# A change to a kernel

A Trainium2 kernel in raw Bass. Each change is traced through the code before it is run; then its result is given, and at the end why.

## The inputs

From the reference program:

~~~python
kernel_name = 'mk_macaron_d1_jaxref_r8_e3f896'
~~~

The reference program's inputs, by name, type and shape:

~~~text
L0_attn_x: float32 [1, 2048, 128]
L0_attn_wq: float32 [128, 128]
L0_attn_bq: float32 [128]
L0_attn_wk: float32 [128, 128]
L0_attn_bk: float32 [128]
L0_attn_wv: float32 [128, 128]
L0_attn_bv: float32 [128]
L0_attn_wo: float32 [128, 128]
L0_attn_bo: float32 [128]
L0_ffn_W_fc: float32 [512, 128]
L0_ffn_ln_w: float32 [512]
L0_ffn_ln_b: float32 [512]
L0_ffn_W_proj: float32 [128, 512]
~~~

## The kernel

This version passes the check below.

~~~python
from contextlib import ExitStack
import numpy as np
import concourse.bass as bass
from concourse import mybir
F32 = mybir.dt.float32
BF16 = mybir.dt.bfloat16
ALU = mybir.AluOpType
ACT = mybir.ActivationFunctionType
AX = mybir.AxisListType
P = 128
S = 2048
D = 128
H = 512
NH = 16
HD = D // NH
NT = S // P
CT = 4
NC = NT // CT
CS = CT * P
KH = H // P
LN_EPS = 1e-5
ABS_EPS = 1e-6
Q_PART = (0, 1, 0, 1, 2, 0)
K_PART = (0, 1, 1, 0, 0, 2)
HR = 64
R_QK = len(Q_PART) * HD
R_ALL = R_QK + 3
PAIRS = NH // 2
SCALE = float(1.0 / np.sqrt(np.float32(HD)))
TURNS = 2 * PAIRS // 2
VW = 2 * HD
VCOLS = NH * VW + 32 - VW
A_STEP = CT * NC
B_STEP = 2 * NT
QH = CS // 2
PV_LAG = 2
LEAD = 25
PRING = 16
NG = NC * PAIRS
UNITS = NG * A_STEP
CUT_AT = 2
REC_AT = 6
OUT_AT = 2
ROW_DMAS = 4
OD_DMAS = 4
LATE = {(NG - 2, 23): ("O", 0), (NG - 2, 27): ("O", 1), (NG - 2, 31): ("O", 2),
        (NG - 1, 7): ("F", 0), (NG - 1, 15): ("F", 1), (NG - 1, 23): ("F", 2)}
QSTEPS = 12
K_CUT = (9, 12)
WARM = 10
SETUP_V = 9
W_DMAS = 11
C_TILE = CT
C_TWO = 2
C_EXP = 3
C_ONE = 1
C_RING = PRING // 2
def rope_tables():
    inv = (1.0 / 10000.0 ** (np.arange(0, HD, 2, dtype=np.float32) / np.float32(HD))).astype(np.float32)
    ang = (np.arange(S, dtype=np.float32)[:, None] * inv[None, :]).astype(np.float32).astype(np.float64)
    cos = np.concatenate([np.cos(ang), np.cos(ang)], 1)
    sin = np.concatenate([-np.sin(ang), np.sin(ang)], 1)
    both = np.stack([cos, sin], 0).astype(np.float32)
    return np.ascontiguousarray(both.reshape(2, NT, P, HD).transpose(2, 0, 1, 3))
def macaron(nc, x, wq, bq, wk, bk, wv, bv, wo, bo, w_fc, ln_w, ln_b, w_proj, out):
    rope_dram = nc.inline_tensor(rope_tables(), name="rope_tables").ap()
    with ExitStack() as ctx:
        def sb(name, shape, dt=F32):
            return ctx.enter_context(nc.sbuf_tensor(name, shape, dt))
        def sem(name):
            return ctx.enter_context(nc.semaphore(name))
        ps = ctx.enter_context(nc.psum_tensor("ps", [P, 8, 512], F32))
        psb = ps[:, :, :].bitcast(BF16)
        FC, TP = 0, 7
        PR = (6, 4)
        TR = (4, 5, 6)
        A0, EXP, PO = 0, (4, 5, 7), 6
        X = sb("X", [P, NT, D])
        X1 = sb("X1", [P, NT, D])
        X2 = sb("X2", [P, NT, D])
        Y = X1
        XB = sb("XB", [P, NT, D])
        ring = sb("ring", [P, PRING, CS])
        hid = ring[:, 0:KH, :]
        sq = ring[:, KH:2 * KH, :]
        sqsum = ring[:, 2 * KH:3 * KH - 1, :]
        XT = ring[:, 3 * KH - 1, :]
        xn = sb("xn", [P, CT, D])
        st = sb("st", [P, NT, 6])
        mv = sb("mv", [P, NT, 2])
        ve = sb("ve", [P, NT])
        rs = sb("rs", [P, NT])
        mean2 = sb("mean2", [P, CT])
        msq4 = sb("msq4", [P, CT])
        var4 = sb("var4", [P, CT])
        rsh = sb("rsh", [P, CT])
        eps = sb("eps", [P, CT])
        half_neg = sb("half_neg", [P, CT])
        ident = sb("ident", [P, P])
        identb = sb("identb", [P, P], BF16)
        ones = sb("ones", [P, P])
        wfc_n = sb("wfc_n", [P, KH, D])
        wpj_n = sb("wpj_n", [P, H])
        tern = sb("tern", [P, 2, H], BF16)
        below = sb("below", [P, 2, H], BF16)
        asum = sb("asum", [P, 2])
        gam = sb("gam", [P, 2])
        thr = sb("thr", [P, 2])
        nthr = sb("nthr", [P, 2])
        WfcT = sb("WfcT", [P, H])
        WpT = sb("WpT", [P, KH, D])
        WpS = sb("WpS", [P, KH, D])
        wbar = sb("wbar", [P, D])
        WpC = sb("WpC", [P, KH, D + 1])
        lnw = sb("lnw", [P, KH])
        lnb = sb("lnb", [P, KH])
        lnbB = sb("lnbB", [P, KH, P])
        halfb = sb("halfb", [P, D])
        w_n = sb("w_n", [P, 4, D])
        WT = sb("WT", [P, 4, D])
        biasB = sb("biasB", [P, 4, D])
        rope = sb("rope", [P, 2, NT, HD])
        qk = ring[:, 4:6, :].rearrange("p n (t d) -> p n t d", t=CT)
        qc = X[:, 0:2 * CT, :].rearrange("p (n t) d -> p n t d", n=2)
        qs = X[:, 2 * CT:4 * CT, :].rearrange("p (n t) d -> p n t d", n=2)
        terms = sb("terms", [P, 2, CT, NH, HR], BF16)
        KT = sb("KT", [P, PAIRS, S], BF16)
        QT = sb("QT", [P, PAIRS, S], BF16)
        XF = QT[:, 0:2, :].rearrange("p j n -> p (j n)").bitcast(F32)
        OT = X[:, :, :].rearrange("p t d -> p (t d)")
        late_rows = terms[:, :, :, :, :].rearrange("p n t h r -> p (n t h r)").bitcast(F32)
        OD = late_rows[:, 0:4 * CS].rearrange("p (c s n) -> p c s n", c=2, s=2)
        xl = late_rows[:, 4 * CS:8 * CS].rearrange("p (c t d) -> p c t d", c=NC, t=CT)
        Vx = sb("Vx", [P, NT, VCOLS])
        mh = sb("mh", [P, 2, 2, CT, NC])
        top = sb("top", [P, 2 * CT])
        cuts = sb("cuts", [P, 2, 2 * CT])
        zeros = sb("zeros", [P, 2 * CT])
        warm_in = sb("warm_in", [P, H], BF16)
        table = sb("table", [P, 2])
        mp = sb("mp", [P, 2, 32], BF16)
        mrow = sb("mrow", [P, 2, 32], BF16)
        outT = sb("outT", [P, 2, QH])
        wo_n = sb("wo_n", [P, D])
        x_in = sem("x_in")
        w_in = sem("w_in")
        wf_in = sem("wf_in")
        ident0 = sem("ident0")
        consts = sem("consts")
        setup_v = sem("setup_v")
        setup_p = sem("setup_p")
        ln_mv = sem("ln_mv")
        ln_ve = sem("ln_ve")
        ln_rs = sem("ln_rs")
        xn_ready = sem("xn_ready")
        xt_done = sem("xt_done")
        xt_ready = sem("xt_ready")
        fc_ready = sem("fc_ready")
        h_ready = sem("h_ready")
        sq_ready = sem("sq_ready")
        hid_used = sem("hid_used")
        h_var = sem("h_var")
        h_rs = sem("h_rs")
        pr_ready = sem("pr_ready")
        x1_ready = sem("x1_ready")
        xb_ready = sem("xb_ready")
        qkv_ready = sem("qkv_ready")
        qk_ev = sem("qk_ev")
        q_step = sem("q_step")
        sin_ready = sem("sin_ready")
        terms_k = sem("terms_k")
        terms_q = sem("terms_q")
        t_done = sem("t_done")
        t_ev = sem("t_ev")
        v_set = sem("v_set")
        m_in = [[sem(f"m_in{h}_{j}") for j in range(PAIRS)] for h in range(2)]
        a_ready = sem("a_ready")
        a_free = sem("a_free")
        b_ready = sem("b_ready")
        p_ready = sem("p_ready")
        pv_done = sem("pv_done")
        po_free = sem("po_free")
        m_step = sem("m_step")
        top_ready = sem("top_ready")
        mp_ready = sem("mp_ready")
        rows_ready = sem("rows_ready")
        o_out = [[sem(f"o_out{h}_{x}") for x in range(2)] for h in range(2)]
        od_rec = sem("od_rec")
        ot_ready = sem("ot_ready")
        turned = sem("turned")
        taken = sem("taken")
        o_ready = sem("o_ready")
        y_ready = sem("y_ready")
        y_out = sem("y_out")
        block = ctx.enter_context(nc.Block())
        def row_slots(h, j, c, a):
            to = QT[HR * h + R_QK:HR * h + R_ALL, j, c * CS:(c + 1) * CS]
            return to.rearrange("r (q a n) -> r q a n", q=CT, a=4)[:, :, a, :]
        def sum_rows(h, kind, half, g):
            j, c = g % PAIRS, g // PAIRS
            r, to = 64 * h + 32 * half + HD * kind, 64 * h + HD * j
            return (OD[to:to + HD, c % 2, kind, half * QH:(half + 1) * QH], outT[r:r + HD, g % 2, :])
        def late_tiles(bank):
            return ps[:, bank, :].rearrange("p (t d) -> p t d", t=CT)
        def o_tiles(c):
            return late_tiles(A0 + c if c < NC - 1 else FC)
        def f_tiles(c):
            return late_tiles((A0 + 3, A0, A0 + 1, FC + 1)[c])
        def chunk(t, c):
            return t[:, bass.ds(c * CT, CT), :]
        @block.sync
        def _(sp):
            sp.dma_start(wfc_n[:, :, :], w_fc.rearrange("(k p) d -> p k d", p=P)).then_inc(wf_in, 16)
            sp.dma_start(wpj_n[:, :], w_proj).then_inc(wf_in, 16)
            sp.dma_start(X[:, :, :], x.rearrange("a (t p) d -> p (a t) d", p=P)).then_inc(x_in, 16)
            def rows(g):
                j, c = g % PAIRS, g // PAIRS
                sp.wait_ge(rows_ready, g + 1)
                for a in range(4):
                    sp.dma_start(row_slots(0, j, c, a), mrow[32 * a:32 * a + 3 * CT, g % 2, :])\
                        .then_inc(m_in[0][j], 16)
            def sums(g):
                sp.wait_ge(po_free, g + C_ONE + 1)
                if g >= 2 * PAIRS and g % PAIRS == 0:
                    sp.wait_ge(ot_ready, g // PAIRS - 1)
                for kind in range(2):
                    for half in range(2):
                        to, at = sum_rows(0, kind, half, g)
                        sp.dma_start(to, at).then_inc(o_out[0][g % 2], 16)
            rows(0)
            for g in range(NG):
                if g:
                    sums(g - 1)
                if g + 1 < NG:
                    rows(g + 1)
            sums(NG - 1)
            for c in range(NC):
                sp.wait_ge(y_ready, c + 1)
                sp.dma_start(out.rearrange("a (t p) d -> p (a t) d", p=P)[:, c * CT:(c + 1) * CT, :],
                             chunk(Y, c)).then_inc(y_out, 16)
            sp.wait_ge(y_out, 16 * NC)
        @block.gpsimd
        def _(pool):
            g = nc.gpsimd
            for free, credit in ((xt_done, C_ONE), (xt_ready, C_ONE), (h_ready, C_TILE), (pr_ready, C_ONE),
                                 (sq_ready, C_ONE), (hid_used, C_ONE),
                                 (x1_ready, C_TWO), (qk_ev, C_TILE), (terms_k, C_ONE), (terms_q, C_ONE),
                                 (t_done, TURNS), (t_ev, C_EXP), (p_ready, C_EXP), (pv_done, C_RING),
                                 (po_free, C_ONE)):
                pool.sem_inc(free, credit)
            g.memset(ident[:, :], 0.0)
            g.memset(identb[:, :], 0.0)
            g.memset(mp[:, :, :], 0.0).then_inc(ident0, 1)
            pool.wait_ge(ident0, 1)
            g.affine_select(out=ident[:, :], in_=ident[:, :], compare_op=ALU.not_equal, fill=1.0, base=0,
                            pattern=[[-1, P]], channel_multiplier=1)
            g.affine_select(out=identb[:, :], in_=identb[:, :], compare_op=ALU.not_equal, fill=1.0, base=0,
                            pattern=[[-1, P]], channel_multiplier=1)
            g.memset(half_neg[:, :], -0.5)
            g.memset(zeros[:, :], 0.0)
            g.memset(warm_in[:, :], 1.0)
            g.memset(eps[:, :], LN_EPS)
            g.memset(WpC[:, :, D:D + 1], 1.0)
            g.memset(ones[:, :], 1.0).then_inc(consts, 1)
            pool.wait_ge(consts, 1)
            def ln_scale(which, c, b):
                n = c + NC * which + 1
                pool.wait_ge(ln_mv, n)
                t = slice(b * CT, (b + 1) * CT)
                g.tensor_tensor(ve[:, t], mv[:, t, 1], eps[:, :], ALU.add).then_inc(ln_ve, 1)
                pool.wait_ge(ln_ve, n)
                g.tensor_tensor(rs[:, t], ve[:, t], half_neg[:, :], ALU.pow).then_inc(ln_rs, 1)
            def residual(p, c):
                g.tensor_tensor(chunk(XB, c), chunk((X, X2)[p], c),
                                halfb[:, :].unsqueeze(1).broadcast_to([P, CT, D]), ALU.add).then_inc(xb_ready, 1)
            def hidden_scale(p, c):
                pool.wait_ge(h_var, c + p * NC + 1)
                g.tensor_tensor(rsh[:, :], var4[:, :], half_neg[:, :], ALU.pow).then_inc(h_rs, 1)
            for c in range(NC):
                ln_scale(0, c, c)
            g.memset(Vx[:, :, :], 0.0).then_inc(v_set, 1)
            pool.wait_ge(v_set, 1)
            g.memset(Vx[:, :, 0:NH * VW].rearrange("p t (h n) -> p t h n", n=VW)[:, :, :, HD:VW], 1.0)
            g.memset(terms[:, 0, :, :, R_QK:HR], 0.0)
            g.memset(terms[:, 1, :, :, R_QK:HR], 1.0).then_inc(v_set, 1)
            pool.wait_ge(setup_v, SETUP_V)
            with pool.Fori(0, NC - 1) as c:
                residual(0, c)
                hidden_scale(0, c)
            ln_scale(1, 0, 0)
            residual(0, NC - 1)
            hidden_scale(0, NC - 1)
            pool.wait_ge(w_in, 16 * W_DMAS)
            def project_chunk(c, more):
                if more:
                    ln_scale(1, c + 1, 0)
                pool.wait_ge(qk_ev, c * CT + 2 * CT)
                for n in range(2):
                    x4 = qk[:, n, :, :].rearrange("p t (h d) -> p t h d", d=HD)
                    s4 = qs[:, n, :, :].rearrange("p t (h d) -> p t h d", d=HD)
                    sin = rope[:, 1, bass.ds(c * CT, CT), :].unsqueeze(2)
                    half = HD // 2
                    g.tensor_tensor(s4[:, :, :, 0:half], x4[:, :, :, half:HD],
                                    sin[:, :, :, 0:half].broadcast_to([P, CT, NH, half]), ALU.mult)
                    g.tensor_tensor(s4[:, :, :, half:HD], x4[:, :, :, 0:half],
                                    sin[:, :, :, half:HD].broadcast_to([P, CT, NH, half]), ALU.mult)\
                        .then_inc(sin_ready, 1)
                g.tensor_tensor(chunk(X2, c), chunk(X1, c),
                                biasB[:, 3, :].unsqueeze(1).broadcast_to([P, CT, D]), ALU.add).then_inc(xb_ready, 1)
            with pool.Fori(0, NC - 1) as c:
                project_chunk(c, True)
            project_chunk(NC - 1, False)
            MSTEPS = 4
            def cut_max(i):
                done = [0]
                def step(ins):
                    done[0] += 1
                    ins.then_inc(m_step, 1)
                    pool.wait_ge(m_step, i * MSTEPS + done[0])
                def by_head(t):
                    return t.rearrange("p (h q) -> p h q", h=2)
                parts = mp[:, i % 2, 0:2 * 3 * CT].rearrange("p (h r q) -> p h r q", h=2, r=3)
                whole, zero = by_head(top[:, :]), by_head(zeros[:, :])
                left, rest = by_head(cuts[:, 0, :]), by_head(cuts[:, 1, :])
                pool.wait_ge(top_ready, i + 1)
                if i >= 2:
                    pool.wait_ge(rows_ready, i - 1)
                step(g.tensor_tensor(parts[:, :, 0, :], zero, whole, ALU.subtract))
                step(g.tensor_tensor(left, whole, parts[:, :, 0, :], ALU.add))
                step(g.tensor_tensor(parts[:, :, 1, :], zero, left, ALU.subtract))
                step(g.tensor_tensor(rest, left, parts[:, :, 1, :], ALU.add))
                g.tensor_tensor(parts[:, :, 2, :], zero, rest, ALU.subtract).then_inc(mp_ready, 1)
                assert done[0] == MSTEPS
            def rows(i):
                j, c = i % PAIRS, i // PAIRS
                pool.wait_ge(rows_ready, i + 1)
                for a in range(4):
                    g.dma_start(row_slots(1, j, c, a), mrow[32 * a + 3 * CT:32 * a + 6 * CT, i % 2, :])\
                        .then_inc(m_in[1][j], 16)
            def sums(i):
                pool.wait_ge(po_free, i + C_ONE + 1)
                if i >= 2 * PAIRS and i % PAIRS == 0:
                    pool.wait_ge(ot_ready, i // PAIRS - 1)
                for kind in range(2):
                    for half in range(2):
                        to, at = sum_rows(1, kind, half, i)
                        g.dma_start(to, at).then_inc(o_out[1][i % 2], 16)
            def divide(c):
                pool.wait_ge(od_rec, c + 1)
                g.tensor_tensor(OT[:, c * CS:(c + 1) * CS], OD[:, c % 2, 0, :], OD[:, c % 2, 1, :], ALU.mult)\
                    .then_inc(ot_ready, 1)
            pool.wait_ge(t_ev, C_EXP + TURNS * NC)
            cut_max(0)
            rows(0)
            for i in range(NG):
                if i:
                    sums(i - 1)
                if i + 1 < NG:
                    cut_max(i + 1)
                    rows(i + 1)
                if i > PAIRS and i % PAIRS == 2:
                    divide(i // PAIRS - 1)
            for c in range(NC - 1):
                ln_scale(2, c, c)
                residual(1, c)
            sums(NG - 1)
            hidden_scale(1, 0)
            ln_scale(2, NC - 1, NC - 1)
            residual(1, NC - 1)
            hidden_scale(1, 1)
            hidden_scale(1, 2)
            hidden_scale(1, 3)
        @block.vector
        def _(dve):
            v = nc.vector
            def rows_of(src, c, i):
                return src[:, bass.ds(c * CT + i, 1), :].rearrange("p t d -> p (t d)")
            def row_stats(src, c, b):
                for i in range(CT):
                    v.bn_stats(st[:, b * CT + i, :], rows_of(src, c, i))
                dve.drain()
                for i in range(CT):
                    last = v.bn_aggr(mv[:, b * CT + i, :], st[:, b * CT + i, :])
                last.then_inc(ln_mv, 1)
            def norm_rows(which, src, c, b):
                dve.wait_ge(ln_rs, c + NC * which + 1)
                if which < 2:
                    dve.wait_ge(xt_done, c + NC * which + C_ONE)
                for i in range(CT):
                    last = v.tensor_scalar(xl[:, c, i, :] if which == 2 else xn[:, i, :], rows_of(src, c, i), mv[:, b * CT + i, 0:1],
                                           rs[:, b * CT + i:b * CT + i + 1], ALU.subtract, ALU.mult)
                last.then_inc(xn_ready, 1)
            chain = [0]
            def link(ins):
                chain[0] += 1
                ins.then_inc(setup_v, 1)
                dve.wait_ge(setup_v, chain[0])
            dve.wait_ge(wf_in, 32)
            natural = (wfc_n[:, :, :].rearrange("p k d -> p (k d)"), wpj_n[:, :])
            v.tensor_reduce(asum[:, 0:1], natural[0], AX.X, ALU.add, apply_absolute_value=True)
            link(v.tensor_reduce(asum[:, 1:2], natural[1], AX.X, ALU.add, apply_absolute_value=True))
            dve.wait_ge(setup_p, 1)
            link(v.tensor_scalar(gam[:, :], ps[:, TP, 0:2], 1.0 / (H * D), ABS_EPS, ALU.mult, ALU.add))
            v.tensor_scalar(thr[:, :], gam[:, :], 0.5, None, ALU.mult)
            link(v.tensor_scalar(nthr[:, :], gam[:, :], -0.5, None, ALU.mult))
            for n in range(2):
                last = v.tensor_scalar(below[:, n, :], natural[n], nthr[:, n:n + 1], None, ALU.is_lt)
            link(last)
            for n in range(2):
                last = v.scalar_tensor_tensor(tern[:, n, :], natural[n], thr[:, n:n + 1], below[:, n, :],
                                              ALU.is_gt, ALU.subtract)
            link(last)
            dve.wait_ge(x_in, 16)
            row_stats(X, 0, 0)
            dve.wait_ge(setup_p, 2)
            v.tensor_copy(WfcT[:, :], psb[:, TR[0], 0:H])
            link(v.tensor_copy(WpT[:, :, :], psb[:, TR[1], 0:H].rearrange("p (k d) -> p k d", k=KH)))
            row_stats(X, 1, 1)
            norm_rows(0, X, 0, 0)
            dve.wait_ge(w_in, 16 * W_DMAS)
            dve.wait_ge(consts, 1)
            for k in range(KH):
                v.tensor_scalar(WpS[:, k, :], WpT[:, k, :], lnw[:, k:k + 1], None, ALU.mult)
                v.tensor_scalar(lnbB[:, k, :], ones[:, :], lnb[:, k:k + 1], None, ALU.mult)
            link(v.tensor_copy(wo_n[:, :].rearrange("p (h j d) -> p h j d", h=2, j=PAIRS),
                               w_n[:, 3, :].rearrange("p (j h d) -> p h j d", j=PAIRS, h=2)))
            norm_rows(0, X, 1, 1)
            row_stats(X, 2, 2)
            row_stats(X, 3, 3)
            norm_rows(0, X, 2, 2)
            dve.wait_ge(setup_p, 3)
            v.tensor_copy(WT[:, :, :], ps[:, TR[0], :].rearrange("p (n d) -> p n d", n=4))
            v.tensor_scalar(halfb[:, :], ps[:, TR[1], 0:D], 0.5, None, ALU.mult)
            link(v.tensor_scalar(wbar[:, :], ps[:, TR[1], D:2 * D], 1.0 / H, None, ALU.mult))
            link(v.tensor_tensor(WpC[:, :, 0:D], WpS[:, :, :], wbar[:, :].unsqueeze(1).broadcast_to([P, KH, D]),
                                 ALU.subtract))
            assert chain[0] == SETUP_V, chain[0]
            norm_rows(0, X, 3, 3)
            def square(p, c, k):
                dve.wait_ge(h_ready, (c + p * NC) * KH + k + C_TILE + 1)
                v.tensor_tensor(sq[:, k, :], hid[:, k, :], hid[:, k, :], ALU.mult)
            def add_square(k):
                dve.drain()
                return v.tensor_tensor(sqsum[:, k - 1, :], sqsum[:, k - 2, :] if k > 1 else sq[:, 0, :],
                                       sq[:, k, :], ALU.add)
            def results(c):
                return ps[:, PR[c]:PR[c] + 2, 0:2 * (D + 2)].rearrange("p b (t n) -> p b t n", t=2)
            def by_bank(t):
                return t.rearrange("p (b t) -> p b t", b=2)
            def variance(p, c, parity):
                o = results(parity)
                dve.wait_ge(pr_ready, c + p * NC + C_ONE + 1)
                v.tensor_scalar(by_bank(mean2[:, :]), o[:, :, :, D], 2.0 / H, None, ALU.mult)
                v.tensor_scalar(by_bank(var4[:, :]), o[:, :, :, D + 1], 4.0 / H, 4.0 * LN_EPS, ALU.mult, ALU.add)
                dve.drain()
                v.tensor_tensor(msq4[:, :], mean2[:, :], mean2[:, :], ALU.mult)
                dve.drain()
                v.tensor_tensor(var4[:, :], var4[:, :], msq4[:, :], ALU.subtract)
                dve.drain()
                v.tensor_scalar(var4[:, :], var4[:, :], 4.0 * LN_EPS, None, ALU.max).then_inc(h_var, 1)
            def update(p, c, parity):
                o = results(parity)
                dst = (X1, Y)[p]
                dve.wait_ge(xb_ready, c + 2 * p * NC + 1)
                dve.wait_ge(h_rs, c + p * NC + 1)
                for i in range(CT):
                    last = v.scalar_tensor_tensor(rows_of(dst, c, i), o[:, i // 2, i % 2, 0:D],
                                                  rsh[:, i:i + 1], rows_of(XB, c, i), ALU.mult, ALU.add)
                last.then_inc((x1_ready, y_ready)[p], 1)
            def squares(p, c):
                for k in range(KH):
                    square(p, c, k)
                    if k:
                        last = add_square(k)
                last.then_inc(sq_ready, 1)
            def chunk_and_next(p, c, parity):
                square(p, c + 1, 0)
                variance(p, c, parity)
                square(p, c + 1, 1)
                add_square(1)
                square(p, c + 1, 2)
                add_square(2)
                update(p, c, parity)
                square(p, c + 1, 3)
                add_square(3).then_inc(sq_ready, 1)
            squares(0, 0)
            with dve.Fori(0, NC // 2 - 1) as d:
                chunk_and_next(0, 2 * d, 0)
                chunk_and_next(0, 2 * d + 1, 1)
            dve.wait_ge(x1_ready, C_TWO + 1)
            row_stats(X1, 0, 0)
            chunk_and_next(0, NC - 2, 0)
            norm_rows(1, X1, 0, 0)
            variance(0, NC - 1, 1)
            update(0, NC - 1, 1)
            dve.wait_ge(v_set, 2)
            dve.wait_ge(x1_ready, NC + C_TWO)
            def by_head(t, n):
                return t[:, n, :, :].rearrange("p t (h d) -> p (t h) d", d=HD)
            def term(n, r):
                return terms[:, n, :, :, :].rearrange("p t h r -> p (t h) r")[:, :, r * HD:(r + 1) * HD]
            def project_chunk(c, more):
                if more:
                    row_stats(X1, c + 1, 0)
                for i in range(CT):
                    dve.wait_ge(qkv_ready, c * CT + i + 1)
                    v.tensor_tensor(qk[:, :, i, :], ps[:, FC + i, 0:2 * D].rearrange("p (n d) -> p n d", n=2),
                                    biasB[:, 0:2, :], ALU.add)
                    last = v.tensor_tensor(
                        Vx[:, bass.ds(c * CT + i, 1), 0:NH * VW].rearrange("p t (h n) -> p (t h) n", n=VW)[:, :, 0:HD],
                        ps[:, FC + i, 2 * D:3 * D].rearrange("p (h n) -> p h n", n=HD),
                        biasB[:, 2, :].rearrange("p (h n) -> p h n", n=HD), ALU.add)
                    last.then_inc(qk_ev, 1)
                if more:
                    norm_rows(1, X1, c + 1, 0)
                done = [0]
                def step(ins):
                    done[0] += 1
                    ins.then_inc(q_step, 1)
                    return done[0]
                def after(n):
                    dve.wait_ge(q_step, c * QSTEPS + n)
                def cosine(n):
                    return step(v.tensor_tensor(qc[:, n, :, :].rearrange("p t (h d) -> p t h d", d=HD),
                                                qk[:, n, :, :].rearrange("p t (h d) -> p t h d", d=HD),
                                                rope[:, 0, bass.ds(c * CT, CT), :].unsqueeze(2)
                                                .broadcast_to([P, CT, NH, HD]), ALU.mult))
                def rotated(n, cos):
                    after(cos)
                    dve.wait_ge(sin_ready, 2 * c + n + 1)
                    return step(v.tensor_tensor(by_head(qk, n), by_head(qc, n), by_head(qs, n), ALU.add))
                def cut(n, r, whole, ready):
                    after(ready)
                    return step(v.tensor_copy(term(n, r), by_head(whole, n)))
                def rest(n, r, whole, ready):
                    after(ready)
                    return step(v.tensor_tensor(by_head(qc, n), by_head(whole, n), term(n, r), ALU.subtract))
                def last_part(n, r, ready):
                    after(ready)
                    return step(v.tensor_tensor(term(n, r), by_head(qc, n), term(n, 1), ALU.subtract))
                dve.wait_ge(qk_ev, c * CT + 2 * CT)
                cos_q = cosine(0)
                cos_k = cosine(1)
                q = rotated(0, cos_q)
                dve.wait_ge(t_done, c * TURNS + PAIRS // 2)
                q0 = cut(0, 0, qk, q)
                k = rotated(1, cos_k)
                left = rest(0, 0, qk, q0)
                v.tensor_copy(term(0, 2), term(0, 0))
                q1 = cut(0, 1, qc, left)
                v.tensor_copy(term(0, 5), term(0, 0))
                last_part(0, 4, q1)
                v.tensor_copy(term(0, 3), term(0, 1)).then_inc(terms_q, 1)
                dve.wait_ge(t_done, c * TURNS + TURNS)
                k0 = cut(1, 0, qk, k)
                left = rest(1, 0, qk, k0)
                k1 = cut(1, 1, qc, left)
                k2 = last_part(1, 5, k1)
                assert (k0, k2, done[0]) == (*K_CUT, QSTEPS)
            with dve.Fori(0, NC - 1) as c:
                project_chunk(c, True)
            project_chunk(NC - 1, False)
            def row_max(n):
                u = n % A_STEP
                q, kb = u % CT, u // CT
                bank = A0 + 2 * (n % 2)
                dve.wait_ge(a_ready, n + 1)
                v.tensor_reduce(mh[:, n // A_STEP % 2, :, q, kb], ps[:, bank:bank + 2, :], AX.X, ALU.max)\
                    .then_inc(a_free, 1)
            def whole_max(i):
                dve.wait_ge(a_free, (i + 1) * A_STEP)
                if i:
                    dve.wait_ge(mp_ready, i)
                v.tensor_reduce(top[:, :], mh[:, i % 2, :, :, :].rearrange("p h q n -> p (h q) n"), AX.X, ALU.max)\
                    .then_inc(top_ready, 1)
            def max_rows(i):
                dve.wait_ge(mp_ready, i + 1)
                if i >= 2:
                    for h in range(2):
                        dve.wait_ge(m_in[h][(i - 2) % PAIRS], 16 * ROW_DMAS * ((i - 2) // PAIRS + 1))
                v.transpose(mrow[:, i % 2, :], mp[:, i % 2, :]).then_inc(rows_ready, 1)
            def reciprocals(c):
                for h in range(2):
                    for x in range(2):
                        dve.wait_ge(o_out[h][x], 16 * OD_DMAS * (c + 1) * PAIRS // 2)
                v.reciprocal(OD[:, c % 2, 1, :], OD[:, c % 2, 1, :]).then_inc(od_rec, 1)
            for n in range(UNITS):
                row_max(n)
                g, u = n // A_STEP, n % A_STEP
                if u == A_STEP - 1:
                    whole_max(g)
                if g and u == CUT_AT - 1:
                    max_rows(g - 1)
                if g > PAIRS and g % PAIRS == 3 and u == REC_AT:
                    reciprocals(g // PAIRS - 1)
            max_rows(NG - 1)
            def take(c):
                dve.wait_ge(turned, c + 1)
                v.tensor_copy(XF[:, c * CS:(c + 1) * CS].rearrange("p (t d) -> p t d", t=CT), f_tiles(c)).then_inc(taken, 1)
            def output_chunk(c):
                dve.wait_ge(o_ready, c + 1)
                v.tensor_tensor(chunk(X2, c), o_tiles(c), chunk(X2, c), ALU.add).then_inc(x1_ready, 1)
                dve.wait_ge(x1_ready, c + NC + C_TWO + 1)
                row_stats(X2, c, c)
            dve.wait_ge(xb_ready, 2 * NC)
            for c in range(NC - 1):
                output_chunk(c)
            dve.wait_ge(b_ready, (NG - 4) * B_STEP)
            for c in range(NC - 1):
                norm_rows(2, X2, c, c)
                if c:
                    take(c - 1)
            take(NC - 2)
            squares(1, 0)
            reciprocals(NC - 1)
            dve.wait_ge(od_rec, NC)
            v.tensor_tensor(OT[:, (NC - 1) * CS:NC * CS], OD[:, (NC - 1) % 2, 0, :], OD[:, (NC - 1) % 2, 1, :],
                            ALU.mult).then_inc(ot_ready, 1)
            square(1, 1, 0)
            variance(1, 0, 0)
            square(1, 1, 1)
            add_square(1)
            output_chunk(NC - 1)
            square(1, 1, 2)
            add_square(2)
            update(1, 0, 0)
            square(1, 1, 3)
            add_square(3).then_inc(sq_ready, 1)
            norm_rows(2, X2, NC - 1, NC - 1)
            square(1, 2, 0)
            variance(1, 1, 1)
            take(NC - 1)
            square(1, 2, 1)
            add_square(1)
            update(1, 1, 1)
            square(1, 2, 2)
            add_square(2)
            square(1, 2, 3)
            add_square(3).then_inc(sq_ready, 1)
            square(1, 3, 0)
            variance(1, 2, 0)
            square(1, 3, 1)
            add_square(1)
            update(1, 2, 0)
            square(1, 3, 2)
            add_square(2)
            square(1, 3, 3)
            add_square(3).then_inc(sq_ready, 1)
            variance(1, NC - 1, 1)
            update(1, NC - 1, 1)
        @block.scalar
        def _(act):
            a = nc.scalar
            act.dma_start(lnw[:, :], ln_w.rearrange("(k p) -> p k", p=P), allow_slow_non_contiguous=True)\
                .then_inc(w_in, 16)
            act.dma_start(lnb[:, :], ln_b.rearrange("(k p) -> p k", p=P), allow_slow_non_contiguous=True)\
                .then_inc(w_in, 16)
            for n, w in enumerate((wq, wk, wv, wo)):
                act.dma_start(w_n[:, n, :], w).then_inc(w_in, 16)
            for n, b in enumerate((bq, bk, bv, bo)):
                act.dma_start(biasB[:, n, :], b.partition_broadcast(P)).then_inc(w_in, 16)
            act.dma_start(rope[:, :, :, :], rope_dram).then_inc(w_in, 16)
            def take_xt(slot, c, to):
                act.wait_ge(xt_done, c + NC * slot + C_ONE + 1)
                a.copy(to, ps[:, TP, :]).then_inc(xt_ready, 1)
            def gelu(p, c, k):
                act.wait_ge(fc_ready, (c + p * NC) * KH + k + 1)
                a.activation(hid[:, k, :], ps[:, FC + k, :], ACT.Gelu).then_inc(h_ready, 1)
            def take_xf(c):
                take_xt(0, c, XF[:, c * CS:(c + 1) * CS])
            def ffn(p):
                if p == 0:
                    take_xf(0)
                for k in range(KH):
                    gelu(p, 0, k)
                if p == 0:
                    for c in range(1, NC):
                        take_xf(c)
                with act.Fori(1, NC) as c:
                    act.wait_ge(hid_used, c + p * NC + C_ONE)
                    act.wait_ge(sq_ready, c + p * NC + C_ONE)
                    for k in range(KH):
                        gelu(p, c, k)
            act.wait_ge(consts, 1)
            a.activation(table[:, 0:1], half_neg[:, 0:1], ACT.Gelu)
            ffn(0)
            act.wait_ge(v_set, 2)
            def project_chunk(c, more):
                if more:
                    take_xt(1, c + 1, XT)
                tk = terms[:, 1, :, :, :].rearrange("p t h r -> p (t h) r")
                def copy_part(to, r):
                    return a.copy(tk[:, :, to * HD:(to + 1) * HD], tk[:, :, r * HD:(r + 1) * HD])
                act.wait_ge(q_step, c * QSTEPS + K_CUT[0])
                copy_part(3, 0)
                copy_part(4, 0)
                act.wait_ge(q_step, c * QSTEPS + K_CUT[1])
                copy_part(2, 1).then_inc(terms_k, 1)
                for m in range(TURNS):
                    to, e = (QT, KT)[m // 4], m % 4
                    act.wait_ge(t_done, c * TURNS + m + TURNS + 1)
                    a.copy(to[:, 2 * e:2 * e + 2, bass.ds(c * CS, CS)],
                           psb[:, TR[m % 3], :].rearrange("p (j n) -> p j n", j=2)).then_inc(t_ev, 1)
            take_xt(1, 0, XT)
            with act.Fori(0, NC - 1) as c:
                project_chunk(c, True)
            project_chunk(NC - 1, False)
            def exp_tile(g, k):
                n = g * B_STEP + k
                act.wait_ge(b_ready, n + 1)
                if k % 2 == 0:
                    act.wait_ge(pv_done, n // 2 + 1)
                a.activation(ring[:, n % PRING, :], ps[:, EXP[n % C_EXP], :], ACT.Exp, scale=SCALE).then_inc(p_ready, 1)
            def take_out(g):
                act.wait_ge(pv_done, (g + 1) * NT + C_RING)
                if g >= 2:
                    for h in range(2):
                        act.wait_ge(o_out[h][g % 2], 16 * OD_DMAS * (g // 2))
                a.copy(outT[:, g % 2, :], ps[:, PO, 0:QH]).then_inc(po_free, 1)
            for g in range(NG):
                for k in range(B_STEP):
                    exp_tile(g, k)
                    if g and k == OUT_AT:
                        take_out(g - 1)
            take_out(NG - 1)
            ffn(1)
        @block.tensor
        def _(pe):
            t = nc.tensor
            def put_xt(slot, c):
                pe.wait_ge(xn_ready, c + NC * slot + 1)
                pe.wait_ge(xt_ready, c + NC * slot + C_ONE)
                for i in range(CT):
                    last = t.transpose(ps[:, TP, i * P:(i + 1) * P], xn[:, i, :], ident[:, :])
                last.then_inc(xt_done, 1)
            def expand_block(p, c, k):
                pe.wait_ge(h_ready, (c + p * NC) * KH + k + 1)
                t.matmul(ps[:, FC + k, :], WfcT[:, k * P:(k + 1) * P], XF[:, bass.ds(c * CS, CS)],
                         start=True, stop=True).then_inc(fc_ready, 1)
            def expand(p, c):
                for k in range(KH):
                    expand_block(p, c, k)
            def warm(n, bank):
                for _ in range(n):
                    t.matmul(ps[:, bank, 0:H], identb[:, :], warm_in[:, :], start=True, stop=True)
            pe.wait_ge(consts, 1)
            pe.wait_ge(setup_v, 1)
            t.matmul(ps[:, TP, 0:2], ones[:, :], asum[:, :], start=True, stop=True).then_inc(setup_p, 1)
            pe.wait_ge(setup_v, 5)
            for n in range(2):
                for k in range(KH):
                    last = t.transpose(psb[:, TR[n], k * P:(k + 1) * P], tern[:, n, k * P:(k + 1) * P], identb[:, :])
            last.then_inc(setup_p, 1)
            warm(WARM, TR[2])
            def other_weights():
                pe.wait_ge(setup_v, 7)
                pe.wait_ge(w_in, 16 * W_DMAS)
                for n in range(4):
                    t.transpose(ps[:, TR[0], n * P:(n + 1) * P], w_n[:, n, :] if n < 3 else wo_n[:, :], ident[:, :])
                for k in range(KH):
                    t.matmul(ps[:, TR[1], 0:D], lnbB[:, k, :], WpT[:, k, :], start=(k == 0), stop=(k == KH - 1))
                for k in range(KH):
                    last = t.matmul(ps[:, TR[1], D:2 * D], ones[:, :], WpS[:, k, :], start=(k == 0),
                                    stop=(k == KH - 1))
                last.then_inc(setup_p, 1)
            put_xt(0, 0)
            pe.wait_ge(xt_ready, C_ONE + 1)
            expand(0, 0)
            put_xt(0, 1)
            other_weights()
            put_xt(0, 2)
            pe.wait_ge(xt_ready, C_ONE + 2)
            expand(0, 1)
            put_xt(0, 3)
            pe.wait_ge(xt_ready, NC + C_ONE)
            pe.wait_ge(setup_v, SETUP_V)
            def out_tile(i, parity):
                bank = PR[parity] + i // 2
                return ps[:, bank, i % 2 * (D + 2):(i % 2 + 1) * (D + 2)]
            def contract(p, c, parity):
                pe.wait_ge(h_ready, (c + p * NC + 1) * KH + C_TILE)
                if p == 0:
                    pe.wait_ge(x1_ready, c + C_TWO - 1)
                elif c >= 2:
                    pe.wait_ge(y_ready, c - 1)
                for i in range(CT):
                    for k in range(KH):
                        last = t.matmul(out_tile(i, parity)[:, 0:D + 1], hid[:, k, i * P:(i + 1) * P], WpC[:, k, :],
                                        start=(k == 0), stop=(k == KH - 1))
                last.then_inc(hid_used, 1)
            def sum_squares(p, c, parity):
                pe.wait_ge(sq_ready, c + p * NC + C_ONE + 1)
                for i in range(CT):
                    last = t.matmul(out_tile(i, parity)[:, D + 1:D + 2], sqsum[:, KH - 2, i * P:(i + 1) * P],
                                    ones[:, 0:1], start=True, stop=True)
                last.then_inc(pr_ready, 1)
            def both(p, c, parity):
                contract(p, c, parity)
                sum_squares(p, c, parity)
            with pe.Fori(0, NC // 2 - 1) as d:
                both(0, 2 * d, 0)
                expand(0, 2 * d + 2)
                both(0, 2 * d + 1, 1)
                expand(0, 2 * d + 3)
            both(0, NC - 2, 0)
            both(0, NC - 1, 1)
            pe.wait_ge(h_ready, NC * KH + C_TILE)
            def project(c):
                pe.wait_ge(xt_ready, c + NC + C_ONE + 1)
                for i in range(CT):
                    pe.wait_ge(qk_ev, c * CT + i + 1)
                    t.matmul(ps[:, FC + i, 0:3 * D], XT[:, i * P:(i + 1) * P],
                             WT[:, 0:3, :].rearrange("p n d -> p (n d)"), start=True, stop=True).then_inc(qkv_ready, 1)
            def turn_terms(c, m):
                n, e = m // 4, m % 4
                if e == 0:
                    pe.wait_ge((terms_q, terms_k)[n], c + C_ONE + 1)
                pe.wait_ge(t_ev, c * TURNS + (C_EXP if m < 3 else m + 1))
                for j in range(2):
                    for i in range(CT):
                        last = t.transpose(psb[:, TR[m % 3], (j * CT + i) * P:(j * CT + i + 1) * P],
                                           terms[:, n, i, 4 * e + 2 * j:4 * e + 2 * j + 2, :]
                                           .rearrange("p h r -> p (h r)"), identb[:, :])
                last.then_inc(t_done, 1)
            put_xt(1, 0)
            project(0)
            pe.wait_ge(x1_ready, NC + C_TWO)
            with pe.Fori(0, NC - 1) as c:
                put_xt(1, c + 1)
                project(c + 1)
                for m in range(TURNS):
                    turn_terms(c, m)
            def max_mm(m):
                n, x = m // 2, m % 2
                g, u = n // A_STEP, n % A_STEP
                j, c = g % PAIRS, g // PAIRS
                h, q, kb = 1 - x, u % CT, u // CT
                rows = slice(HR * h, HR * h + R_QK)
                if x == 0 and n >= 2:
                    pe.wait_ge(a_free, n - 1)
                at = c * CS + q * P
                mm = t.matmul(ps[:, A0 + 2 * (n % 2) + h, :], QT[rows, j, at:at + P],
                              KT[rows, j, kb * CS:(kb + 1) * CS], start=True, stop=True)
                if x:
                    mm.then_inc(a_ready, 1)
            def exp_mm(g, k):
                kt, h = k // 2, k % 2
                n, j, c = g * B_STEP + k, g % PAIRS, g // PAIRS
                rows = slice(HR * h, HR * h + R_ALL)
                if k == 0:
                    for x in range(2):
                        pe.wait_ge(m_in[x][j], (c + 1) * 16 * ROW_DMAS)
                if n >= C_EXP:
                    pe.wait_ge(p_ready, n + 1)
                t.matmul(ps[:, EXP[n % C_EXP], :], KT[rows, j, kt * P:(kt + 1) * P], QT[rows, j, c * CS:(c + 1) * CS],
                         start=True, stop=True).then_inc(b_ready, 1)
            def pv_tile(n):
                g, kt = n // NT, n % NT
                if kt == 0:
                    pe.wait_ge(po_free, g + C_ONE)
                pe.wait_ge(p_ready, 2 * (n + 1) + C_EXP)
                for h in range(2):
                    col = (2 * (g % PAIRS) + h) * VW
                    for half in range(2):
                        r = 64 * h + 32 * half
                        mm = t.matmul(ps[r:r + 32, PO, 0:QH], Vx[:, kt, col:col + 32],
                                      ring[:, (2 * n + h) % PRING, half * QH:(half + 1) * QH],
                                      start=(kt == 0), stop=(kt == NT - 1))
                mm.then_inc(pv_done, 1)
            def late(kind, c):
                if kind == "O":
                    pe.wait_ge(ot_ready, c + 1)
                    if c < NC - 1:
                        pe.wait_ge(a_free, UNITS)
                    else:
                        pe.wait_ge(h_ready, (c - 2 + NC) * KH + C_TILE + 1)
                    for i in range(CT):
                        at = c * CS + i * P
                        last = t.matmul(o_tiles(c)[:, i, :], OT[:, at:at + P], WT[:, 3, :], start=True, stop=True)
                    last.then_inc(o_ready, 1)
                else:
                    pe.wait_ge(xn_ready, c + 2 * NC + 1)
                    if c == NC - 1:
                        pe.wait_ge(h_ready, (c - 1 + NC) * KH + C_TILE + 2)
                    for i in range(CT):
                        last = t.transpose(f_tiles(c)[:, i, :], xl[:, c, i, :], ident[:, :])
                    last.then_inc(turned, 1)
            for m in range(TURNS):
                turn_terms(NC - 1, m)
                if m == 2:
                    pe.wait_ge(qk_ev, NT + C_TILE)
                    pe.wait_ge(t_ev, TURNS * NC // 2 + C_EXP)
                if m >= 2:
                    for x in range(2):
                        max_mm(2 * (m - 2) + x)
            for m in range(2 * (TURNS - 2), 2 * LEAD):
                if m == A_STEP:
                    pe.wait_ge(t_ev, TURNS * NC + C_EXP)
                max_mm(m)
                if m >= A_STEP and m % 2:
                    warm(1, EXP[1])
            pe.wait_ge(xt_ready, 2 * NC + C_ONE)
            for g in range(NG):
                for k in range(B_STEP):
                    n = g * B_STEP + k
                    exp_mm(g, k)
                    if n + 2 * LEAD < 2 * UNITS:
                        max_mm(n + 2 * LEAD)
                    if k % 2 and n // 2 >= PV_LAG:
                        pv_tile(n // 2 - PV_LAG)
                    if (g, k) in LATE:
                        late(*LATE[g, k])
            for n in range(NG * NT - PV_LAG, NG * NT):
                pv_tile(n)
            pe.wait_ge(taken, NC - 1)
            expand(1, 0)
            pe.wait_ge(p_ready, NG * B_STEP + C_EXP)
            pe.wait_ge(po_free, NG + C_ONE)
            expand(1, 1)
            both(1, 0, 0)
            late("O", NC - 1)
            for k in range(1, KH):
                expand_block(1, 2, k)
            pe.wait_ge(x1_ready, 2 * NC + C_TWO)
            expand_block(1, 2, 0)
            both(1, 1, 1)
            late("F", NC - 1)
            contract(1, 2, 0)
            pe.wait_ge(taken, NC)
            expand(1, 3)
            sum_squares(1, 2, 0)
            both(1, 3, 1)
_INS = ['L0_attn_x', 'L0_attn_wq', 'L0_attn_bq', 'L0_attn_wk', 'L0_attn_bk', 'L0_attn_wv', 'L0_attn_bv',
        'L0_attn_wo', 'L0_attn_bo', 'L0_ffn_W_fc', 'L0_ffn_ln_w', 'L0_ffn_ln_b', 'L0_ffn_W_proj']
_OUTS = [((1, S, D), 'float32')]
def kernel(**inputs):
    import numpy as _np
    import concourse.bacc as _bacc
    from concourse import mybir as _mybir
    from concourse.bass_utils import run_bass_kernel_spmd as _run
    nc = _bacc.Bacc("TRN2", target_bir_lowering=False, num_devices=1)
    arrays, args = {}, []
    for name in _INS:
        a = _np.ascontiguousarray(inputs[name])
        arrays[f"in_{name}_dram"] = a
        args.append(nc.dram_tensor(f"in_{name}_dram", a.shape, _mybir.dt.from_np(a.dtype), kind="ExternalInput").ap())
    for i, (shape, dtype) in enumerate(_OUTS):
        dt = _mybir.dt.from_np(_np.dtype(dtype))
        args.append(nc.dram_tensor(f"out_{i}_dram", shape, dt, kind="ExternalOutput").ap())
    macaron(nc, *args)
    r = _run(nc, [arrays], core_ids=[0])
    return r.results[0]["out_0_dram"]
~~~

## The check

Each version is built for the chip and then run in the instruction-level simulator with its race detector on. The run must end, and the outputs must be finite and agree with the reference within bounds. A version can fail by a data race, a semaphore race, a deadlock, NaN or inf, wrong values, a read of memory that it has not written, or a refusal by the build. The simulator fills memory that was never written with NaN and refuses most reads of bytes that still belong to an earlier tile. The race detector takes semaphore waits and drains, with what follows from them, as order. Queue order serves between TensorE's matmuls and transposes, except in the row-tile case below; on another engine it does not order a compute instruction's write after an earlier compute instruction's read, whatever the distance. It also counts as data races, when nothing orders them, two engines on one PSUM bank and 32-partition quadrant, reads included; two matmuls from different row tiles of one tiling mode into one bank and quadrant; and two Pool instructions in which different Q7 cores both read or both write the same 16 partitions, the cores being counted from each operand's start partition. A wait on an engine's compute instruction covers its earlier compute instructions. Most reads of SBUF or PSUM bytes last written under another tensor's name are refused, padding included.

## Change 1, to the kernel above

~~~diff
--- before.py
+++ after.py
@@ -43,6 +43,9 @@
 OUT_AT = 2
 ROW_DMAS = 4
 OD_DMAS = 4
+WIDE_FROM = (2 * (UNITS - LEAD) + 3) // 4 * 4
+WIDE = 5
+WIDE_OUT_AT = 6
 LATE = {(NG - 2, 23): ("O", 0), (NG - 2, 27): ("O", 1), (NG - 2, 31): ("O", 2),
         (NG - 1, 7): ("F", 0), (NG - 1, 15): ("F", 1), (NG - 1, 23): ("F", 2)}
 QSTEPS = 12
@@ -203,9 +206,14 @@
         def late_tiles(bank):
             return ps[:, bank, :].rearrange("p (t d) -> p t d", t=CT)
         def o_tiles(c):
-            return late_tiles(A0 + c if c < NC - 1 else FC)
+            return late_tiles(A0 + c % 2 if c < NC - 1 else FC)
         def f_tiles(c):
-            return late_tiles((A0 + 3, A0, A0 + 1, FC + 1)[c])
+            return late_tiles((A0 + 1, A0, A0 + 1, FC + 1)[c])
+        def exp_bank(n):
+            if n < WIDE_FROM:
+                return EXP[n % C_EXP]
+            i = (n - WIDE_FROM) % WIDE
+            return EXP[(WIDE_FROM + i) % C_EXP] if i < C_EXP else A0 + i - 1
         def chunk(t, c):
             return t[:, bass.ds(c * CT, CT), :]
         @block.sync
@@ -710,7 +718,7 @@
                 act.wait_ge(b_ready, n + 1)
                 if k % 2 == 0:
                     act.wait_ge(pv_done, n // 2 + 1)
-                a.activation(ring[:, n % PRING, :], ps[:, EXP[n % C_EXP], :], ACT.Exp, scale=SCALE).then_inc(p_ready, 1)
+                a.activation(ring[:, n % PRING, :], ps[:, exp_bank(n), :], ACT.Exp, scale=SCALE).then_inc(p_ready, 1)
             def take_out(g):
                 act.wait_ge(pv_done, (g + 1) * NT + C_RING)
                 if g >= 2:
@@ -720,7 +728,7 @@
             for g in range(NG):
                 for k in range(B_STEP):
                     exp_tile(g, k)
-                    if g and k == OUT_AT:
+                    if g and k == (OUT_AT if g * B_STEP < WIDE_FROM else WIDE_OUT_AT):
                         take_out(g - 1)
             take_out(NG - 1)
             ffn(1)
@@ -850,9 +858,13 @@
                 if k == 0:
                     for x in range(2):
                         pe.wait_ge(m_in[x][j], (c + 1) * 16 * ROW_DMAS)
-                if n >= C_EXP:
+                if n >= WIDE_FROM + WIDE:
+                    pe.wait_ge(p_ready, n - WIDE + 1 + C_EXP)
+                elif n >= WIDE_FROM + C_EXP:
+                    pe.wait_ge(a_free, UNITS)
+                elif n >= C_EXP:
                     pe.wait_ge(p_ready, n + 1)
-                t.matmul(ps[:, EXP[n % C_EXP], :], KT[rows, j, kt * P:(kt + 1) * P], QT[rows, j, c * CS:(c + 1) * CS],
+                t.matmul(ps[:, exp_bank(n), :], KT[rows, j, kt * P:(kt + 1) * P], QT[rows, j, c * CS:(c + 1) * CS],
                          start=True, stop=True).then_inc(b_ready, 1)
             def pv_tile(n):
                 g, kt = n // NT, n % NT
@@ -906,15 +918,22 @@
                     exp_mm(g, k)
                     if n + 2 * LEAD < 2 * UNITS:
                         max_mm(n + 2 * LEAD)
-                    if k % 2 and n // 2 >= PV_LAG:
-                        pv_tile(n // 2 - PV_LAG)
+                    if n < WIDE_FROM:
+                        if k % 2 and n // 2 >= PV_LAG:
+                            pv_tile(n // 2 - PV_LAG)
+                    elif k % 4 == 1:
+                        for b in range(2 if n > WIDE_FROM + 1 else 1):
+                            pv_tile(n // 2 - PV_LAG - (2 if n > WIDE_FROM + 1 else 1) + b)
                     if (g, k) in LATE:
                         late(*LATE[g, k])
-            for n in range(NG * NT - PV_LAG, NG * NT):
+            pe.wait_ge(taken, NC - 1)
+            expand_block(1, 0, 0)
+            expand_block(1, 0, 1)
+            for n in range(NG * NT - PV_LAG - 2, NG * NT):
                 pv_tile(n)
-            pe.wait_ge(taken, NC - 1)
-            expand(1, 0)
             pe.wait_ge(p_ready, NG * B_STEP + C_EXP)
+            expand_block(1, 0, 2)
+            expand_block(1, 0, 3)
             pe.wait_ge(po_free, NG + C_ONE)
             expand(1, 1)
             both(1, 0, 0)
~~~

### Trace

1. Hunks in order.
 - Constants: adds `WIDE_FROM`, `WIDE`, `WIDE_OUT_AT`.
 - Bank maps: `o_tiles` uses `A0 + c % 2`, `f_tiles(0)` moves from bank 3 to bank 1, and `exp_bank` is new.
 - ACT: `exp_tile` reads `exp_bank(n)`; `take_out` moves to k = 6 where `g * B_STEP >= WIDE_FROM`.
 - PE `exp_mm`: new waits on `p_ready` and `a_free`, and new banks.
 - PE main loop: `pv_tile` goes in pairs at `k % 4 == 1`; `pv_done` is touched.
 - PE tail: `expand(1, 0)` is split around the last `pv_tile` calls, whose range starts two earlier.

2. Numbers. NC = 4, PAIRS = 8, NG = 32, A_STEP = 16, UNITS = 512, B_STEP = 32. `WIDE_FROM` = (2*487 + 3)//4*4 = 977//4*4 = 976, which is g = 30, k = 16. There are 1024 exp tiles, so 48 are wide. 976 % 3 = 1, so the wide banks for i = 0..4 are 5, 7, 4, 2, 3.

3. Does a wide `exp_mm` overwrite an unread bank? Tiles 976, 977 and 978 use banks 5, 7 and 4, last used by 973, 974 and 975. `p_ready >= n + 1` with its credit of 3 means tile n-3 is finished, which matches. Tiles 979 and 980 use banks 2 and 3. The last `max_mm` is m = 1023, issued at n = 973, and `pe.wait_ge(a_free, UNITS)` puts every `row_max` read first. From 981, `p_ready >= n - 1` means n-4 exps are done, so tile n-5 is read. The bank rotation closes.

4. Can the new `a_free` wait hang? At n = 979 every `max_mm` has been issued. `max_rows(30)` must have run before n = 960, since `exp_mm` at (30, 0) waits for its rows. What remains on DVE up to `row_max(511)` needs only `a_ready` and earlier Pool work. `a_free` reaches 512, so there is no cycle.

5. `take_out(30)` moved to k = 6 of g = 31, tile 998. `pv_tile(496)` waits `po_free` 32 and falls at n = 1001. Pool's `sums(30)`, then `ln_scale(2, 0, 0)`, then DVE's norm, feed `late("F", 0)` at n = 999. ACT can finish tile 998 and take out without anything later on PE, so this does not hang.

6. The `pv_tile` sequence by hand. At n = 975 (k = 15) the old branch gives 487 - 2 = 485. At n = 977 (k = 17), `n > WIDE_FROM + 1` is false, so one call is made: 488 - 2 - 1 = 485. At n = 981: 490 - 4 = 486, then 487. At n = 985: 488, 489. At n = 1021: 506, 507. The tail gives 508 to 511. Tile 485 is therefore issued twice. It is g = 30, kt = 5, so `start` is False and its contribution is added twice to numerator and denominator. That weights one key tile double for pair 6 of chunk 3: a value error, and one surplus `pv_done`.

7. What does the surplus count do to ring reuse? `exp_tile(n)` asks for `pv_done >= n // 2 + 1`, meant to cover tile n//2 - 8, and now covers one less. However, `b_ready >= n + 1` covers earlier PE instructions. At n = 984 PE has already issued through 487, while the slot needs 484; at n = 1020 it has issued through 505, while 502 is needed. The ring stays ordered.

8. What does it do to `take_out`? For g = 30 the wait is 504, or 496 completions, now reached at tile 494. `exp_mm(998)` follows tiles 494 and 495, issued at n = 997, so ACT's `b_ready` wait for tile 998 covers them. For g = 31 the wait is 520, or 512 completions, reached at tile 510 because 513 are made. Tile 511 follows all exp matmuls, so no `b_ready` wait covers it. ACT's copy from bank 6 and the writes of `pv_tile(511)` are unordered. The Trainium skill's PSUM page says that two engines on one bank and quadrant collide.

9. Are the narrowed `o_tiles` safe? O(0) goes to bank 0 at (30, 23), n = 983; O(1) to bank 1 at n = 987; O(2) again to bank 0 at (30, 31), n = 991. DVE reads bank 0 in `output_chunk(0)`: `v.tensor_tensor(chunk(X2, c), o_tiles(c), ...)`, which increments `x1_ready`. Before O(2), PE waits on `ot_ready >= 3`, from Pool's `divide(2)` at i = 26, and on `a_free >= 512`, from the row maxima before the read. Between n = 983 and 991, PE otherwise waits only on `p_ready`, from ACT, which waits on nothing later from DVE. No wait follows the read of O(0). The matmuls of O(2) and that DVE read on bank 0, all four quadrants, are unordered. In the old map O(2) had bank 2 to itself.

10. `f_tiles`: F(0) in bank 1 waits `xn_ready` 9, which DVE posts after `output_chunk(2)`, so O(1) has been read. F(1) in bank 0 follows the read of O(2) the same way. F(2) reuses bank 1 and waits `xn_ready` 11, posted by the norm of c = 2, which comes after `take(0)` on DVE and so covers it. These close.

11. Tail: `expand_block(1, 0, 0)` and block 1 write banks 0 and 1 after `taken >= 3`. Blocks 2 and 3 use banks 2 and 3 after `p_ready` 1027, when every exp is read. `hid` slots 0 to 3 are written by ACT after `take_out(31)` and after these matmuls, which follow the last `pv_tile` reads on PE. Nothing new opens.

12. Weighing: step 9 is a pair of accesses with no order on any schedule, met near n = 991. Step 8 is a second such pair, later. The doubled tile of step 6 would also spoil values, but these are compared only after the run. No operand is illegal and no cycle was found, so the forecast is a data race first, in PSUM bank 0 between O(2) and DVE's read of O(0).

Verdict before the run: it fails with a data race (chance of passing: 2 in 100).

### Result

The version failed with a data race.

~~~text
PsumBankConflict: PSUM bank conflict (core 0): PE WRITE(ps) and the earlier DVE READ(ps) both use PSUM bank 0, partitions 0-31, and nothing orders them: the earlier instruction is DVE instruction #856 and engine PE is only synchronized with DVE instructions through #853.
Prior Instruction I-2951 : DVE TensorTensor wait:S[o_ready]>=1 out=[dt.float32@X2_set:[[2048, 128], [1, 512]]] in=[dt.float32@ps_set:[[4096, 128], [1, 512]], dt.float32@X2_set:[[2048, 128], [1, 512]]] op=AluOpType.add  update:S[x1_ready]++1
Current Instruction I-12569 :  PE Matmult wait:S[a_free]>=512 out=[dt.float32@ps_set:[[4096, 128], [1, 128]]] in=[dt.float32@WT_set+384:[[512, 128], [1, 128]], dt.float32@X_set+1024:[[2048, 128], [1, 128]]] start_tensor_calc=True stop_tensor_calc=True tile_size=(128, 128) tile_position=(0, 0) 
~~~

## Trying a fix

Step 9 found it: I-12569 is O(2)'s bank-0 matmul, which waits `a_free` 512; I-2951, DVE #856, reads O(0). PE is synchronized only through DVE #853. O(2) needs `x1_ready` 7. The patch also removes step 6's duplicate tile 485, curing step 8's surplus count.

~~~diff
--- before.py
+++ after.py
@@ -885,4 +885,6 @@
                     if c < NC - 1:
                         pe.wait_ge(a_free, UNITS)
+                        if c >= 2:
+                            pe.wait_ge(x1_ready, c - 2 + NC + C_TWO + 1)
                     else:
                         pe.wait_ge(h_ready, (c - 2 + NC) * KH + C_TILE + 1)
@@ -922,7 +924,7 @@
                         if k % 2 and n // 2 >= PV_LAG:
                             pv_tile(n // 2 - PV_LAG)
-                    elif k % 4 == 1:
-                        for b in range(2 if n > WIDE_FROM + 1 else 1):
-                            pv_tile(n // 2 - PV_LAG - (2 if n > WIDE_FROM + 1 else 1) + b)
+                    elif k % 4 == 1 and n > WIDE_FROM + 1:
+                        for b in range(2):
+                            pv_tile(n // 2 - PV_LAG - 2 + b)
                     if (g, k) in LATE:
                         late(*LATE[g, k])
~~~

Count 7 is posted by DVE's read of O(0), so O(2) follows it. That read needs O(0), issued at n = 983, and `max_rows(31)`, whose rows PE needs at n = 992 anyway, so no cycle appears. Tiles 485, 486 and onward to 511 now run once; `pv_done` 504 falls on tile 495 at n = 997, before tile 998, and 520 on tile 511. An unseen ordering gap among the wide banks is the remaining risk. Chance of passing: 90 in 100.

The patched version passed the check.

The run confirms that the race on bank 0 is gone and that no other fault is met (simulator only, not run on a chip). The patch cures the fault. It gives up some overlap: O(2), and the PE work queued behind it, now wait for DVE's add of O(0). No run tested the second hunk alone, so its need is shown only by the recount in steps 6 and 8.

## Why change 1 failed

The rule is the check's, and also that of the Trainium skill's PSUM page: a TensorE write and a VectorE read that touch one bank and quadrant at the same time collide, which raises an error and can give wrong data. The check asks for an order between them. Before the change O(2) was the only late tile in bank 2. A chip would be harmed whenever the two overlap, and an early O(2) would replace O(0)'s results.

The trace in hindsight. Step 9 decided it. Its "PE otherwise waits only on `p_ready`" is false: O(1) at n = 987 also waits `ot_ready >= 2` and `a_free`, neither of which covers the read. Step 11 is false in "these matmuls, which follow the last `pv_tile` reads": `expand_block(1, 0, 0)` and `expand_block(1, 0, 1)` come before tiles 508 to 511. Its conclusion stands, since those tiles read ring slots 8 to 15, `hid` is slots 0 to 3, and `take_out(31)` waits for all the tiles once `pv_done` is exact. The result settles step 9. The doubled tile of step 6 and the early `take_out(31)` of step 8 recount correctly, but no run showed them; the patched version issues tile 485 once, so it has neither.

To carry over. When a change folds several PSUM outputs onto fewer banks, find for each reuse a wait, direct or through a chain of waits over other engines, that rests on a semaphore posted by the last reader of the old contents or by a later compute instruction or drain of its engine; a semaphore posted by that engine earlier, such as `a_free` here, does not cover the read.
